# A change to a kernel

A Trainium2 kernel in raw Bass. Each change is traced through the code before it is run; then its result is given, and at the end why.

## The inputs

From the reference program:

~~~python
kernel_name = 'mk_decoder_postln_d1_seqx_r8_53f84c'
~~~

The reference program's inputs, by name, type and shape:

~~~text
x: float32 [32, 128, 128]
ctx_512: float32 [32, 128, 64]
L0_attn_w_qkv: float32 [192, 128]
L0_attn_w_out: float32 [128, 64]
L0_attn_b_out: float32 [128]
L0_xattn_Wq: float32 [128, 128]
L0_xattn_bq: float32 [128]
L0_xattn_Wk: float32 [64, 128]
L0_xattn_bk: float32 [128]
L0_xattn_Wv: float32 [64, 128]
L0_xattn_bv: float32 [128]
L0_xattn_Wo: float32 [128, 128]
L0_xattn_bo: float32 [128]
L0_ffn_clip_x: float32 [1]
L0_ffn_clip_down: float32 [1]
L0_ffn_w_gate: float32 [352, 128]
L0_ffn_w_up: float32 [352, 128]
L0_ffn_w_down: float32 [128, 352]
~~~

## The kernel

This version passes the check below. Parts that the changes do not touch are left out, as marked.

~~~python
from contextlib import ExitStack
import concourse.bass as bass
from concourse import mybir
ALU = mybir.AluOpType
ACT = mybir.ActivationFunctionType
F32 = mybir.dt.float32
F16 = mybir.dt.float16
BF16 = mybir.dt.bfloat16
X = mybir.AxisListType.X
XY = mybir.AxisListType.XY
P = 128
SEQS = 32
B = 4
GROUPS = SEQS // B
N = B * P
INNER = 64
CTX = 64
HEADS = 16
D_K = 8
STRIPS = 4
HB = HEADS // STRIPS
BANKS = B * STRIPS
FF = 352
RC = 3
ROWS = [min(P, FF - P * r) for r in range(RC)]
EPS = 1e-5
QMAX = 127.0
MAGIC = 12582912.0
NEG = -3.0e38
MAX_HI = 256.0
SELF_SCALE = INNER ** -0.5
CROSS_SCALE = D_K ** -0.5
STACK = 3 * STRIPS * 16
PLACED = HB * 16
SLOTS = BANKS
LOAD_AT, XB_AT, XT_AT, XT_OUT_AT = 0, 0, 0, 1
QP_AT, QP_OUT_AT = 2, 3
SIM_AT, SIM_MAX_AT, PROBS_AT = 4, 5, 6
SPLIT_AT = 4
V1_AT, V1_OUT_AT = 6, 7
CT_AT, CT_OUT_AT = 8, 9
PT_AT, PT_OUT_AT = 9, 10
K_AT, K_HI_AT, K_LO_AT = 10, 11, 11
ATT_AT, Y1_AT, LN1_AT, X1_AT, X1B_AT = 11, (12, 13), 14, 16, 17
V_AT, V_OUT_AT = 13, 14
X1T_AT, X1T_OUT_AT = 17, 18
Q_AT, Q_HI_AT, Q_LO_AT = 19, 20, 21
KBD_AT = (19, 20, 24, 25)
Q2_AT = 27
P1_AT = 26
MAX_AT = P1_AT + 1
MSP_AT, MT_AT, MT_OUT_AT, PLACE_AT = (34, 42), (35, 43), (36, 44), 37
P2_AT = 42
PV_AT = P2_AT + 2
OTS_AT, OT_AT, NORM_AT = PV_AT + STRIPS, PV_AT + STRIPS + 1, PV_AT + STRIPS + 2
CNT_AT, CNT_OUT_AT = 71, 72
O_AT, Y2_AT, STATS2_AT, LN2_AT, AMAX_AT = 79, 80, 81, 82, 86
END = SLOTS * (GROUPS - 1) + AMAX_AT + 1
KBD_ZERO_AT = (5, 20, 30)
FFN_WEIGHTS_AT = (13, 22)
KST_SET = 12
KCONST_SET, BV_SET, WOUT_SET, WQK_SET, WVO_SET = 6, 7, 8, 9, 10
WKV_SET, VX_SET, BO_SET = 14, 20, 21
SCALE_X, SCALE_H = 6, 11
def build(nc, x, ctx_in, w_qkv, w_out, b_out, wq, bq, wk, bk, wv, bv, wo, bo, clip_x, clip_down,
          w_gate, w_up, w_down, out):
    with ExitStack() as ctx:
        def sb(name, shape, dt=F32):
            return ctx.enter_context(nc.sbuf_tensor(name, shape, dt))
        def pb(name, shape):
            return ctx.enter_context(nc.psum_tensor(name, shape, F32))
        def sem(name):
            return ctx.enter_context(nc.semaphore(name))
# ... lines 74 to 81 left out
        mhalf = sb("mhalf", [P, B])
# ... lines 83 to 114 left out
        sig = sb("sig", [1, 2])
# ... lines 116 to 130 left out
        mv1 = sb("mv1", [P, B, 2])
        ln1 = sb("ln1", [P, 4, B])
# ... lines 133 to 143 left out
        q2 = [sb(f"q2_{i}", [P, HB, N], F16) for i in range(2)]
# ... lines 145 to 155 left out
        y2 = sb("y2", [P, B, P])
        st2 = sb("st2", [P, B, 6])
        mv2 = sb("mv2", [P, B, 2])
        ln2 = sb("ln2", [P, 4, B])
        xres = sb("xres", [P, GROUPS, B, P])
# ... lines 161 to 163 left out
        OT = pb("OT", [P, N])
        G = [pb(f"G{i}", [P, N]) for i in range(3)]
# ... lines 166 to 170 left out
        pool_set = sem("pool_set")
# ... lines 172 to 196 left out
        ln1_step = sem("ln1_step")
# ... lines 198 to 231 left out
        pe_o = sem("pe_o")
        y2_done = sem("y2_done")
        st2_done = sem("st2_done")
        mv2_done = sem("mv2_done")
        ln2_step = sem("ln2_step")
        x2_done = sem("x2_done")
        def due(slot, at):
            g, rest = divmod(slot - at, SLOTS)
            return g if rest == 0 and 0 <= g < GROUPS else None
        def place_maxima(engine, g, half):
            engine.wait_ge(mt_done, 2 * g + half + 1)
            engine.wait_ge(q_copied[g % 2], 16 * (g // 2 + 1))
            cols = slice(half * N // 2, (half + 1) * N // 2)
            for hb in range(HB):
                engine.dma_start(q2[g % 2][3:P:16, hb, cols], m_t[8 * hb:8 * hb + 8, cols]).then_inc(m_placed[half], 16)
        def bank_due(slot, at):
            g, k = divmod(slot - at, SLOTS)
            return (g, k) if 0 <= g < GROUPS else (None, None)
        def up_to(engine, s, n, total):
            n = min(n, total)
            if n > 0:
                engine.wait_ge(s, n)
        amax_done = sem("amax_done")
        out_done = sem("out_done")
        clip_e = sb("clip_e", [1, 2])
        clip_1 = sb("clip_1", [1, 2])
# ... lines 258 to 261 left out
        scol = sb("scol", [P, 2, 2])
        wgu_c = sb("wgu_c", [P, 2 * RC])
        wds_c = sb("wds_c", [P, P])
        xq_a, xq_b = ([q1[i][:].rearrange("p g n -> p (g n)").bitcast(F32)[:, N * k:N * (k + 1)].rearrange("p (b d) -> p b d", b=B)
                       for i in range(2)] for k in range(2))
        xq_t = sb("xq_t", [P, GROUPS, N], BF16)
        gate = [sb(f"gate{i}", [P, N]) for i in range(3)]
        up = [sb(f"up{i}", [P, N]) for i in range(2)]
        vx_flat = vx_all[:].rearrange("p r b h e -> p (r b h e)")
        ha = [vx_flat[:, RC * N * i:RC * N * (i + 1)].rearrange("p (r n) -> p r n", r=RC) for i in range(2)]
        hq = [vx_flat[:, 2 * RC * N:3 * RC * N].bitcast(BF16)[:, RC * N * i:RC * N * (i + 1)].rearrange("p (r n) -> p r n", r=RC) for i in range(2)]
        z = [vx_flat[:, (3 * RC + i) * N:(3 * RC + i + 1) * N].rearrange("p (b d) -> p b d", b=B) for i in range(2)]
        y3 = [q2[i][:].rearrange("p g n -> p (g n)").bitcast(F32)[:, 0:N].rearrange("p (b d) -> p b d", b=B) for i in range(2)]
        st3 = sb("st3", [P, B, 6])
        mv3 = sb("mv3", [P, B, 2])
        ln3 = sb("ln3", [P, 4, B])
        GATE = [S1[:, 0, :], S1[:, 1, :], OT[:]]
        UP = [G[0][:], G[1][:], G[2][:]]
        fw_step = sem("fw_step")
        fw_pe = sem("fw_pe")
        fw_done = sem("fw_done")
        sc_step = sem("sc_step")
        sc_pe = sem("sc_pe")
        xqa_done = sem("xqa_done")
        xqb_done = sem("xqb_done")
        pe_xq = sem("pe_xq")
        xq_done = sem("xq_done")
        pe_gu = sem("pe_gu")
        gate_done = sem("gate_done")
        up_done = sem("up_done")
        h01_done = sem("h01_done")
        h2_done = sem("h2_done")
# ... lines 294 to 298 left out
        pe_down = sem("pe_down")
        z_done = sem("z_done")
        y3_done = sem("y3_done")
        st3_done = sem("st3_done")
        mv3_done = sem("mv3_done")
        ln3_step = sem("ln3_step")
        out_ready = sem("out_ready")
        stored = [sem(f"stored{i}") for i in range(2)]
        def ffn_weights_vector(dve):
            n = [0]
            def step(instruction):
                n[0] += 1
                instruction.then_inc(fw_step, 1)
                dve.wait_ge(fw_step, n[0])
# ... lines 313 to 326 left out
        def ffn_weights_tensor(pe):
            pe.wait_ge(fw_step, 12)
            pe.wait_ge(dve_set, BO_SET)
            for c in range(2 * RC):
                nc.tensor.transpose(S2[:, c // 4, P * (c % 4):P * (c % 4) + P], wgu[:, c, :], ident[:])
            for r in range(RC):
                nc.tensor.transpose(OT[0:ROWS[r], P * r:P * r + P], wd_sb[:, P * r:P * r + ROWS[r]], ident[:])
            nc.tensor.matmul(OT[:, P * RC:P * RC + P], ones[:], wd_diag[:], start=True, stop=True).then_inc(fw_pe, 1)
        def ffn_weights_scalar(act):
            act.wait_ge(fw_pe, 1)
            nc.scalar.activation(wgu_t[:, 0:4, :], S2[:, 0, :].rearrange("p (c i) -> p c i", c=4), ACT.Copy, bias=-MAGIC).then_inc(fw_done, 1)
            nc.scalar.activation(wgu_t[:, 4:6, :], S2[:, 1, 0:2 * P].rearrange("p (c i) -> p c i", c=2), ACT.Copy, bias=-MAGIC).then_inc(fw_done, 1)
            nc.scalar.activation(wd_t[:, 0:2, :], OT[:, 0:2 * P].rearrange("p (c i) -> p c i", c=2), ACT.Copy, bias=-MAGIC).then_inc(fw_done, 1)
            nc.scalar.activation(wd_t[0:ROWS[2], 2, :], OT[0:ROWS[2], 2 * P:3 * P], ACT.Copy, bias=-MAGIC).then_inc(fw_done, 1)
            nc.scalar.activation(wds_b[:], OT[:, 3 * P:4 * P], ACT.Copy).then_inc(fw_done, 1)
            nc.scalar.activation(clip_e[:], clips[:], ACT.Exp, scale=-1.0).then_inc(fw_done, 1)
        def ffn_sync(sp):
            for c in range(GROUPS):
                sp.wait_ge(out_ready, B * (c + 1))
                sp.dma_start(out[B * c:B * c + B].rearrange("b s d -> s b d"), z[c % 2]).then_inc(stored[c % 2], 16)
            for i in range(2):
                sp.wait_ge(stored[i], 16 * GROUPS // 2)
        def ffn_pool(pool):
            pool.wait_ge(x2_done, B * GROUPS)
            nc.gpsimd.memset(hid[ROWS[2]:P, :, 2, :], 0.0).then_inc(pool_set, 1)
            for c in range(GROUPS):
                n = RC * c + 2
                pool.wait_ge(gate_done, n + 1)
                pool.wait_ge(up_done, c + 1)
                nc.gpsimd.tensor_tensor(hid[0:ROWS[2], c, 2, :], up[c % 2][0:ROWS[2], :], gate[n % 3][0:ROWS[2], :], ALU.mult).then_inc(h2_done, 1)
            def quantise_2(c):
                pool.wait_ge(hb_done, c + 1)
                up_to(pool, pe_down, c - 1, GROUPS)
                nc.gpsimd.tensor_scalar(hq[c % 2][:, 2, :], ha[c % 2][:, 2, :], 1.0, -MAGIC, ALU.mult, ALU.add).then_inc(hq2_done, 1)
            quantise_2(0)
            for c in range(GROUPS):
                if c + 1 < GROUPS:
                    quantise_2(c + 1)
                pool.wait_ge(z_done, c + 1)
                up_to(pool, out_ready, B * (c - 1), B * GROUPS)
                nc.gpsimd.tensor_tensor(y3[c % 2], z[c % 2], xres[:, c], ALU.add).then_inc(y3_done, 1)
                pool.wait_ge(mv3_done, B * (c + 1))
                up_to(pool, out_ready, B * c, B * GROUPS)
                nc.gpsimd.tensor_scalar(ln3[:, 0, :], mv3[:, :, 1], EPS, None, ALU.add).then_inc(ln3_step, 1)
                pool.wait_ge(ln3_step, 4 * c + 1)
                nc.gpsimd.tensor_tensor(ln3[:, 1, :], ln3[:, 0, :], mhalf[:], ALU.pow).then_inc(ln3_step, 1)
                pool.wait_ge(ln3_step, 4 * c + 2)
                nc.gpsimd.tensor_tensor(ln3[:, 2, :], mv3[:, :, 0], ln3[:, 1, :], ALU.mult).then_inc(ln3_step, 1)
                pool.wait_ge(ln3_step, 4 * c + 3)
                nc.gpsimd.tensor_scalar(ln3[:, 3, :], ln3[:, 2, :], -1.0, 0.0, ALU.mult, ALU.add).then_inc(ln3_step, 1)
        def ffn_scalar(act):
            def input_out(g):
                act.wait_ge(pe_xq, g + 1)
                nc.scalar.activation(xq_t[:, g, :], S2[:, g % 2, :], ACT.Copy, bias=-MAGIC).then_inc(xq_done, 1)
            input_out(0)
            for c in range(GROUPS):
                if c + 1 < GROUPS:
                    input_out(c + 1)
                for r in range(RC):
                    n, m = RC * c + r, ROWS[r]
                    act.wait_ge(pe_gu, n + 1)
                    if n == 0:
                        act.wait_ge(sc_step, SCALE_X)
                    if c >= 1:
                        if r < 2:
                            act.wait_ge(h01_done, 2 * (c - 1) + r + 1)
                        else:
                            act.wait_ge(h2_done, c)
                    nc.scalar.activation(gate[n % 3][0:m, :], GATE[n % 3][0:m, :], ACT.Silu, scale=wgu_c[0:m, r:r + 1]).then_inc(gate_done, 1)
                    if r == 2:
                        up_to(act, h2_done, c - 1, GROUPS)
                        nc.scalar.activation(up[c % 2][0:m, :], UP[n % 3][0:m, :], ACT.Copy, scale=wgu_c[0:m, RC + r:RC + r + 1]).then_inc(up_done, 1)
            def quantise(c):
                if c == 0:
                    act.wait_ge(sc_step, SCALE_H)
                    act.wait_ge(pool_set, KST_SET + 1)
                    act.wait_ge(h2_done, GROUPS)
                up_to(act, hq_done, c - 1, GROUPS)
                up_to(act, hq2_done, c - 1, GROUPS)
                nc.scalar.activation(ha[c % 2][:], hid[:, c], ACT.Copy, bias=MAGIC, scale=scol[:, 1, 1:2]).then_inc(ha_done, 1)
            def norm(c):
                act.wait_ge(ln3_step, 4 * (c + 1))
                for b in range(B):
                    nc.scalar.activation(z[c % 2][:, b, :], y3[c % 2][:, b, :], ACT.Identity, bias=ln3[:, 3, b:b + 1],
                                         scale=ln3[:, 1, b:b + 1]).then_inc(out_ready, 1)
            quantise(0)
            quantise(1)
            for c in range(GROUPS):
                if c + 2 < GROUPS:
                    quantise(c + 2)
                norm(c)
        def ffn_tensor(pe):
            def scale_of(i):
                pe.wait_ge(sc_step, (1, SCALE_X + 1)[i])
                nc.tensor.transpose(S2[0:1, 1, 0:P], pmax[:, i:i + 1], ident[:]).then_inc(sc_pe, 1)
                pe.wait_ge(sc_step, (4, SCALE_X + 4)[i])
                nc.tensor.matmul(S2[:, 1, P:P + 2], ones[0:1, :], srow[0:1, i, :], start=True, stop=True).then_inc(sc_pe, 1)
            def input_in(g):
                pe.wait_ge(xqb_done, g + 1)
                up_to(pe, xq_done, g - 1, GROUPS)
                for b in range(B):
                    last = nc.tensor.transpose(S2[:, g % 2, P * b:P * b + P], xq_b[g % 2][:, b, :], ident[:])
                last.then_inc(pe_xq, 1)
            pe.wait_ge(exp_done, BANKS * GROUPS)
            scale_of(0)
            pe.wait_ge(fw_done, 6)
            pe.wait_ge(sc_step, SCALE_X)
            input_in(0)
            for c in range(GROUPS):
                if c + 1 < GROUPS:
                    input_in(c + 1)
                pe.wait_ge(xq_done, c + 1)
                for r in range(RC):
                    n, m = RC * c + r, ROWS[r]
                    up_to(pe, gate_done, n - 2, RC * GROUPS)
                    if c >= 1:
                        if r < 2:
                            pe.wait_ge(h01_done, 2 * (c - 1) + r + 1)
                        else:
                            pe.wait_ge(up_done, c)
                    nc.tensor.matmul(GATE[n % 3][0:m, :], wgu_t[:, r, 0:m], xq_t[:, c, :], start=True, stop=True)
                    nc.tensor.matmul(UP[n % 3][0:m, :], wgu_t[:, RC + r, 0:m], xq_t[:, c, :], start=True, stop=True).then_inc(pe_gu, 1)
            scale_of(1)
            for c in range(GROUPS):
                pe.wait_ge(hq_done, c + 1)
                pe.wait_ge(hq2_done, c + 1)
                if c == 0:
                    pe.wait_ge(h01_done, 2 * GROUPS)
                up_to(pe, z_done, c - 1, GROUPS)
                for b in range(B):
                    for r in range(RC):
                        last = nc.tensor.matmul(G[c % 2][:, P * b:P * b + P], hq[c % 2][0:ROWS[r], r, P * b:P * b + P], wd_t[0:ROWS[r], r, :],
                                                start=(r == 0), stop=(r == RC - 1))
                last.then_inc(pe_down, 1)
        def ffn_vector(dve):
            n = [0]
            def step(instruction):
                n[0] += 1
                instruction.then_inc(sc_step, 1)
                dve.wait_ge(sc_step, n[0])
            def scale_of(i, values):
                step(nc.vector.tensor_reduce(pmax[:, i:i + 1], values, X, ALU.max))
                dve.wait_ge(sc_pe, 2 * i + 1)
                step(nc.vector.tensor_reduce(gmax[:, i:i + 1], S2[0:1, 1, 0:P], X, ALU.max))
                step(nc.vector.tensor_scalar(srow[:, i, 0:1], gmax[:, i:i + 1], sig[:, i:i + 1], None, ALU.mult))
                step(nc.vector.reciprocal(srow[:, i, 1:2], srow[:, i, 0:1]))
                dve.wait_ge(sc_pe, 2 * i + 2)
                step(nc.vector.tensor_copy(scol[:, i, :], S2[:, 1, P:P + 2]))
            dve.wait_ge(fw_done, 6)
            nc.vector.tensor_scalar(clip_1[:], clip_e[:], 1.0, None, ALU.add).then_inc(fw_step, 1)
            dve.wait_ge(fw_step, 14)
            nc.vector.reciprocal(clip_e[:], clip_1[:]).then_inc(fw_step, 1)
            dve.wait_ge(fw_step, 15)
            nc.vector.tensor_scalar(sig[:], clip_e[:], 1.0 / QMAX, None, ALU.mult).then_inc(fw_step, 1)
            dve.wait_ge(fw_step, 16)
            dve.wait_ge(amax_done, GROUPS)
            scale_of(0, amax2[:])
            step(nc.vector.tensor_scalar(wgu_c[:], wgu_s[:], scol[:, 0, 0:1], None, ALU.mult))
            def quantise_input(g):
                up_to(dve, xqb_done, g - 1, GROUPS)
                nc.vector.tensor_scalar(xq_a[g % 2], xres[:, g], scol[:, 0, 1:2], QMAX, ALU.mult, ALU.min).then_inc(xqa_done, 1)
                dve.wait_ge(xqa_done, g + 1)
                up_to(dve, pe_xq, g - 1, GROUPS)
                nc.vector.tensor_scalar(xq_b[g % 2], xq_a[g % 2], -QMAX - 1.0, MAGIC, ALU.max, ALU.add).then_inc(xqb_done, 1)
            quantise_input(0)
            quantise_input(1)
            for c in range(GROUPS):
                if c + 2 < GROUPS:
                    quantise_input(c + 2)
                for r in range(RC):
                    k = RC * c + r
                    if r < 2:
                        dve.wait_ge(gate_done, k + 1)
                        nc.vector.scalar_tensor_tensor(hid[:, c, r, :], UP[k % 3], wgu_c[:, RC + r:RC + r + 1], gate[k % 3][:],
                                                       ALU.mult, ALU.mult).then_inc(h01_done, 1)
                        dve.wait_ge(h01_done, 2 * c + r + 1)
                        nc.vector.tensor_reduce(hmax[:, k:k + 1], hid[:, c, r, :], X, ALU.max, apply_absolute_value=True).then_inc(hmax_done, 1)
                    elif c >= 1:
                        dve.wait_ge(h2_done, c)
# ... lines 506 to 512 left out
            step(nc.vector.tensor_scalar(wds_c[:], wds_b[:], scol[:, 1, 0:1], None, ALU.mult))
            def quantise(c):
                dve.wait_ge(ha_done, c + 1)
                nc.vector.tensor_scalar(ha[c % 2][:], ha[c % 2][:], MAGIC + QMAX, MAGIC - QMAX - 1.0, ALU.min, ALU.max).then_inc(hb_done, 1)
                dve.wait_ge(hb_done, c + 1)
                up_to(dve, pe_down, c - 1, GROUPS)
                nc.vector.tensor_scalar(hq[c % 2][:, 0:2, :], ha[c % 2][:, 0:2, :], -MAGIC, None, ALU.add).then_inc(hq_done, 1)
            quantise(0)
            for c in range(GROUPS):
                if c + 1 < GROUPS:
                    quantise(c + 1)
                dve.wait_ge(pe_down, c + 1)
                if c >= 2:
                    dve.wait_ge(stored[c % 2], 16 * (c // 2))
                nc.vector.tensor_tensor(z[c % 2], G[c % 2][:].rearrange("p (b d) -> p b d", b=B),
                                        wds_c[:].unsqueeze(1).broadcast_to([P, B, P]), ALU.mult).then_inc(z_done, 1)
                dve.wait_ge(y3_done, c + 1)
                if c >= 1:
                    dve.wait_ge(ln3_step, 4 * c)
                for b in range(B):
                    nc.vector.bn_stats(st3[:, b, :], y3[c % 2][:, b, :]).then_inc(st3_done, 1)
                for b in range(B):
                    dve.wait_ge(st3_done, B * c + b + 1)
                    nc.vector.bn_aggr(mv3[:, b, :], st3[:, b, :]).then_inc(mv3_done, 1)
        block = ctx.enter_context(nc.Block())
        @block.sync
        def _(sp):
            def load_x(t):
                up_to(sp, pe_xt, t - 1, GROUPS)
                up_to(sp, xb_done, t - 1, GROUPS)
                sp.dma_start(xt[t % 2][:], x[B * t:B * t + B].rearrange("b s d -> s b d")).then_inc(x_loaded[t % 2], 16)
            def load_ctx(t):
                up_to(sp, cs_done, t - 1, GROUPS)
                sp.dma_start(ct[t % 2][:], ctx_in[B * t:B * t + B].rearrange("b s d -> s b d")).then_inc(c_loaded[t % 2], 16)
            load_x(0)
            sp.dma_start(wqkv_sb[:], w_qkv.rearrange("(a e) d -> e a d", a=3)).then_inc(w_first, 16)
            sp.dma_start(wout_sb[:], w_out).then_inc(w_first, 16)
            load_ctx(0)
            for slot in range(END):
                t = due(slot, LOAD_AT)
                if t is not None and t + 1 < GROUPS:
                    load_x(t + 1)
                    load_ctx(t + 1)
                t = due(slot, K_HI_AT)
                if t is not None:
                    sp.wait_ge(kh_done, t + 1)
                    up_to(sp, kbd_done, STRIPS * t, STRIPS * GROUPS)
                    if t == 0:
                        sp.wait_ge(pool_set, KST_SET)
                    for s, part in ((0, k_hi), (2, k_hi), (1, k_lo)):
                        if s == 2 and due(slot, K_HI_AT + 2 * SLOTS) is not None:
                            place_maxima(sp, t - 2, 1)
                        if s == 1:
                            sp.wait_ge(km_done, t + 1)
                        for g in range(HB):
                            sp.dma_start(kst[s:P:4, g, :], part[32 * g:32 * g + 32, :]).then_inc(k_stacked, 16)
                t = due(slot, K_HI_AT + 2 * SLOTS)
                if t is not None and t + 2 >= GROUPS:
                    place_maxima(sp, t, 1)
                t = due(slot, Q_HI_AT)
                if t is not None:
                    sp.wait_ge(qh_done, t + 1)
                    up_to(sp, s1_filled, BANKS * (t - 1), BANKS * GROUPS)
                    if t >= 2:
                        sp.wait_ge(q_copied[t % 2], 16 * (t // 2))
                    if t == 0:
                        sp.wait_ge(pool_set, KST_SET)
                    for s, part in enumerate((q_hi, q_hi, q_lo)):
                        if s == 2:
                            sp.wait_ge(qm_done, t + 1)
                        for g in range(HB):
                            sp.dma_start(q1[t % 2][s:P:4, g, :], part[32 * g:32 * g + 32, :]).then_inc(q_stacked[t % 2], 16)
                t = due(slot, Q2_AT)
                if t is not None:
                    sp.wait_ge(q_stacked[t % 2], STACK * (t // 2 + 1))
                    up_to(sp, s2_filled, BANKS * (t - 1), BANKS * GROUPS)
                    sp.dma_start(q2[t % 2][:], q1[t % 2][:]).then_inc(q_copied[t % 2], 16)
            ffn_sync(sp)
        @block.gpsimd
        def _(pool):
            nc.gpsimd.memset(ident[:], 0.0).then_inc(pool_set, 1)
            nc.gpsimd.memset(maskf[:], 0.0).then_inc(pool_set, 1)
            nc.gpsimd.memset(kcol[:], 0.0).then_inc(pool_set, 1)
            pool.wait_ge(pool_set, 3)
            nc.gpsimd.affine_select(out=ident[:], in_=ident[:], compare_op=ALU.not_equal, fill=1.0, base=0,
                                    pattern=[[-1, P]], channel_multiplier=1).then_inc(pool_set, 1)
            nc.gpsimd.affine_select(out=maskf[:], in_=maskf[:], compare_op=ALU.is_ge, fill=NEG, base=0,
                                    pattern=[[-1, P]], channel_multiplier=1).then_inc(pool_set, 1)
            for k, (row, fill) in enumerate(((3, MAX_HI), (19, 1.0))):
                nc.gpsimd.affine_select(out=kcol[:, k, :], in_=kcol[:, k, :], compare_op=ALU.not_equal, fill=fill,
                                        base=-row, pattern=[[-32, 4]], channel_multiplier=1).then_inc(pool_set, 1)
            nc.gpsimd.memset(mhalf[:], -0.5).then_inc(pool_set, 1)
            def split_ctx(t):
                pool.wait_ge(c_loaded[t % 2], 16 * (t // 2 + 1))
                up_to(pool, pe_ct, t - 1, GROUPS)
                hi, lo = cs[t % 2][:, :, 0, :], cs[t % 2][:, :, 1, :]
                nc.gpsimd.tensor_scalar(hi, ct[t % 2][:], 1.0, 0.0, ALU.mult, ALU.add).then_inc(cs_step, 1)
                pool.wait_ge(cs_step, t + 1)
                nc.gpsimd.tensor_tensor(lo, ct[t % 2][:], hi, ALU.subtract).then_inc(cs_done, 1)
            def norm_factors(step, base, mv, ln):
                nc.gpsimd.tensor_scalar(ln[:, 0, :], mv[:, :, 1], EPS, None, ALU.add).then_inc(step, 1)
                pool.wait_ge(step, base + 1)
                nc.gpsimd.tensor_tensor(ln[:, 1, :], ln[:, 0, :], mhalf[:], ALU.pow).then_inc(step, 1)
                pool.wait_ge(step, base + 2)
                nc.gpsimd.tensor_tensor(ln[:, 2, :], mv[:, :, 0], ln[:, 1, :], ALU.mult).then_inc(step, 1)
                pool.wait_ge(step, base + 3)
                nc.gpsimd.tensor_scalar(ln[:, 3, :], ln[:, 2, :], -1.0, 0.0, ALU.mult, ALU.add).then_inc(step, 1)
            pool.wait_ge(dve_set, KCONST_SET)
            nc.gpsimd.memset(kst[:], 0.0).then_inc(pool_set, 1)
            pool.wait_ge(pool_set, 9)
            nc.gpsimd.tensor_scalar(kst[:], kst[:], 1.0, kconst[:, 0:1], ALU.mult, ALU.add).then_inc(pool_set, 1)
            for q in q1:
                nc.gpsimd.memset(q[:], 0.0).then_inc(pool_set, 1)
            for slot in range(END):
                t = due(slot, XB_AT)
                if t is not None:
# ... lines 629 to 631 left out
                    up_to(pool, y1_done, B * t, B * GROUPS)
                    nc.gpsimd.tensor_tensor(xb[:], xt[t % 2][:], bout_b[:].unsqueeze(1).broadcast_to([P, B, P]), ALU.add).then_inc(xb_done, 1)
                if slot in KBD_ZERO_AT:
                    nc.gpsimd.memset(kbd[KBD_ZERO_AT.index(slot)], 0.0).then_inc(kbd_zero, 1)
                t = due(slot, X1B_AT)
                if t is not None:
                    pool.wait_ge(x1_done, 2 * (t + 1))
                    pool.wait_ge(x1h_done, 2 * (t + 1))
                    if t == 0:
                        pool.wait_ge(dve_set, BO_SET)
                    nc.gpsimd.tensor_tensor(xres[:, t], x1[:], bo_b[:].unsqueeze(1).broadcast_to([P, B, P]), ALU.add).then_inc(x1b_done, 1)
                t = due(slot, SPLIT_AT)
                if t is not None:
                    split_ctx(t)
                t = due(slot, PLACE_AT)
                if t is not None:
                    place_maxima(pool, t, 0)
                t = due(slot, LN1_AT)
                if t is not None:
                    pool.wait_ge(mv1_done, B * (t + 1))
                    up_to(pool, x1_done, 2 * t, 2 * GROUPS)
                    norm_factors(ln1_step, 4 * t, mv1, ln1)
                    pool.wait_ge(ln1_step, 4 * t + 4)
                    up_to(pool, pe_x1t, t, GROUPS)
                    for b in (2, 3):
                        nc.gpsimd.tensor_scalar(x1[:, b, :], y1[:, b, :], ln1[:, 1, b:b + 1], ln1[:, 3, b:b + 1],
                                                ALU.mult, ALU.add).then_inc(x1h_done, 1)
                t = due(slot, LN2_AT)
                if t is not None:
                    pool.wait_ge(mv2_done, B * (t + 1))
                    up_to(pool, x2_done, B * t, B * GROUPS)
                    norm_factors(ln2_step, 4 * t, mv2, ln2)
                    pool.wait_ge(ln2_step, 4 * t + 4)
                    for b in range(B):
                        nc.gpsimd.tensor_scalar(xres[:, t, b, :], y2[:, b, :], ln2[:, 1, b:b + 1], ln2[:, 3, b:b + 1],
                                                ALU.mult, ALU.add).then_inc(x2_done, 1)
            ffn_pool(pool)
        @block.scalar
        def _(act):
            act.dma_start(bout_b[:], b_out.unsqueeze(0).broadcast_to([P, P])).then_inc(w_first, 16)
            act.dma_start(wk2[0:CTX, :], wk).then_inc(w_cross, 16)
            act.dma_start(wk2[CTX:P, :], wk).then_inc(w_cross, 16)
# ... lines 674 to 676 left out
            act.dma_start(wo_sb[:], wo).then_inc(w_cross, 16)
            act.dma_start(bq_c[:], bq.unsqueeze(1)).then_inc(w_cross, 16)
            act.dma_start(bk_c[:], bk.unsqueeze(1)).then_inc(w_cross, 16)
            act.dma_start(bv_c[:], bv.unsqueeze(1)).then_inc(w_cross, 16)
            act.dma_start(bo_b[:], bo.unsqueeze(0).broadcast_to([P, P])).then_inc(w_cross, 16)
            act.dma_start(clips[:, 0:1], clip_x.unsqueeze(0)).then_inc(w_ffn, 16)
            act.dma_start(clips[:, 1:2], clip_down.unsqueeze(0)).then_inc(w_ffn, 16)
            for k, w in enumerate((w_gate, w_up)):
                act.dma_start(wgu[:, RC * k:RC * k + 2, :], w[0:2 * P, :].rearrange("(r p) d -> p r d", p=P)).then_inc(w_ffn, 16)
                act.dma_start(wgu[0:ROWS[2], RC * k + 2, :], w[2 * P:FF, :]).then_inc(w_ffn, 16)
            act.dma_start(wd_sb[:], w_down).then_inc(w_ffn, 16)
            def copy_out(dst, src, done):
                nc.scalar.activation(dst, src, ACT.Copy).then_inc(done, 1)
            for slot in range(END):
# ... lines 691 to 751 left out
                if t is not None:
                    act.wait_ge(pe_q, t + 1)
                    if t >= 1:
                        act.wait_ge(q_stacked[(t - 1) % 2], STACK * ((t - 1) // 2 + 1))
                    nc.scalar.activation(q_hi[:], G[2][:], ACT.Identity, bias=bq_c[:, 0:1]).then_inc(qh_done, 1)
                for half in range(2):
                    t = due(slot, MT_OUT_AT[half])
                    if t is not None:
                        act.wait_ge(pe_mt, 2 * t + half + 1)
                        if t >= 1:
                            act.wait_ge(m_placed[half], PLACED * t)
                        cols = slice(half * N // 2, (half + 1) * N // 2)
                        copy_out(m_t[:, cols], G[0][0:2 * HEADS, 0:N // 2].bitcast(F16)[:, cols], mt_done)
                t = due(slot, CNT_OUT_AT)
                if t is not None:
                    act.wait_ge(pe_cnt, t + 1)
                    up_to(act, pe_o, t, GROUPS)
                    copy_out(cn_t[:], G[0][:], cnt_done)
                if slot == FFN_WEIGHTS_AT[1]:
                    ffn_weights_scalar(act)
                t, k = bank_due(slot, P2_AT)
                if t is not None:
                    n = BANKS * t + k
                    act.wait_ge(s2_filled, n + 1)
                    up_to(act, pv_done, n - 3, BANKS * GROUPS)
                    nc.scalar.activation(ex[n % 4][:], S2[:, n % 2, :], ACT.Exp, scale=CROSS_SCALE).then_inc(exp_done, 1)
            ffn_scalar(act)
        @block.tensor
        def _(pe):
            pe.wait_ge(w_first, 48)
            pe.wait_ge(pool_set, 8)
            nc.tensor.matmul(S1[:, 0, 0:P], wqkv_sb[:, 0, :], wqkv_sb[:, 1, :], start=True, stop=True).then_inc(pe_set, 1)
            nc.tensor.transpose(S1[0:INNER, 1, 0:P], wout_sb[:], ident[:]).then_inc(pe_set, 1)
# ... lines 785 to 789 left out
            def transpose4(bank, src, done):
                for b in range(B):
                    last = nc.tensor.transpose(bank[:, P * b:P * b + P], src(b), ident[:])
                last.then_inc(done, 1)
            def product4(bank, lhs, rhs, done):
                for b in range(B):
                    last = nc.tensor.matmul(bank[:, P * b:P * b + P], lhs(b), rhs(b), start=True, stop=True)
                last.then_inc(done, 1)
# ... lines 798 to 805 left out
            def bank_free(i, slot):
                before = [(at + SLOTS * min((slot - 1 - at) // SLOTS, GROUPS - 1), at, done, per, first)
                          for at, done, per, first in users[i] if at < slot]
                if before:
                    when, at, done, per, first = max(before, key=lambda user: user[0])
                    pe.wait_ge(done, per * ((when - at) // SLOTS) + first)
# ... lines 812 to 947 left out
        def _(dve):
# ... lines 949 to 971 left out
            def stats(src, st, mv, y_sem, st_sem, mv_sem, n, sequences=range(B)):
                for b in sequences:
                    dve.wait_ge(y_sem, B * n + b + 1)
                    nc.vector.bn_stats(st[:, b, :], src[:, b, :]).then_inc(st_sem, 1)
                for b in sequences:
                    dve.wait_ge(st_sem, B * n + b + 1)
                    nc.vector.bn_aggr(mv[:, b, :], st[:, b, :]).then_inc(mv_sem, 1)
            for slot in range(END):
# ... lines 980 to 1030 left out
                for b in range(B):
                    t = due(slot, NORM_AT + STRIPS * b)
                    if t is not None:
# ... lines 1034 to 1036 left out
                        up_to(dve, norm_done, n, B * GROUPS)
                        nc.vector.reciprocal(rden[:], ot[:, :, :, D_K]).then_inc(rden_done, 1)
                        dve.wait_ge(rden_done, n + 1)
                        up_to(dve, pe_cnt, t - 1, GROUPS)
                        nc.vector.tensor_tensor(cn[t % 2][:, b, :].rearrange("p (g j d) -> p j g d", g=HB, j=STRIPS), ot[:, :, :, 0:D_K],
                                                rden[:].unsqueeze(3).broadcast_to([P, STRIPS, HB, D_K]), ALU.mult).then_inc(norm_done, 1)
                t = due(slot, Y2_AT)
                if t is not None:
                    dve.wait_ge(pe_o, t + 1)
                    dve.wait_ge(x1b_done, t + 1)
                    up_to(dve, x2_done, B * t, B * GROUPS)
                    for b in range(B):
                        nc.vector.tensor_tensor(y2[:, b, :], G[0][:, P * b:P * b + P], xres[:, t, b, :], ALU.add).then_inc(y2_done, 1)
                t = due(slot, STATS2_AT)
                if t is not None:
                    stats(y2, st2, mv2, y2_done, st2_done, mv2_done, t)
                t = due(slot, AMAX_AT)
                if t is not None:
                    dve.wait_ge(x2_done, B * (t + 1))
                    nc.vector.tensor_reduce(amax2[:, t:t + 1], xres[:, t], XY, ALU.max, apply_absolute_value=True).then_inc(amax_done, 1)
                for j in range(STRIPS):
                    t = due(slot, KBD_AT[j])
                    if t is not None:
                        dve.wait_ge(k_stacked, STACK * (t + 1))
                        if t < 3:
                            dve.wait_ge(kbd_zero, t + 1)
                        up_to(dve, s2_filled, BANKS * (t - 2), BANKS * GROUPS)
                        rows = slice(32 * j, 32 * j + 32)
                        nc.vector.tensor_copy(kbd[t % 3][rows, :, :, j, :].rearrange("p g b k -> p (g b) k"),
                                              kst[rows].rearrange("p g (b k) -> p (g b) k", b=B)).then_inc(kbd_done, 1)
                if slot == 2:
                    dve.wait_ge(pe_set, 4)
                    nc.vector.tensor_tensor(bo_b[:], bo_b[:], S2[:, 1, 0:P], ALU.add).then_inc(dve_set, 1)
            ffn_vector(dve)
_INS = ["x", "ctx_512", "L0_attn_w_qkv", "L0_attn_w_out", "L0_attn_b_out", "L0_xattn_Wq", "L0_xattn_bq", "L0_xattn_Wk",
        "L0_xattn_bk", "L0_xattn_Wv", "L0_xattn_bv", "L0_xattn_Wo", "L0_xattn_bo", "L0_ffn_clip_x", "L0_ffn_clip_down",
        "L0_ffn_w_gate", "L0_ffn_w_up", "L0_ffn_w_down"]
def kernel(**inputs):
# ... lines 1075 to 1080 left out
    for name in _INS:
        a = _np.ascontiguousarray(inputs[name])
        arrays[f"in_{name}_dram"] = a
        args.append(nc.dram_tensor(f"in_{name}_dram", a.shape, _mybir.dt.from_np(a.dtype), kind="ExternalInput").ap())
    args.append(nc.dram_tensor("out_dram", (32, 128, 128), _mybir.dt.float32, kind="ExternalOutput").ap())
# ... lines 1086 to 1089 left out
~~~

## The check

Each version is built for the chip and then run in the instruction-level simulator with its race detector on. The run must end, and the outputs must be finite and agree with the reference within bounds. A version can fail by a data race, a semaphore race, a deadlock, NaN or inf, wrong values, a read of memory that it has not written, or a refusal by the build. The simulator fills memory that was never written with NaN and refuses most reads of bytes that still belong to an earlier tile. The race detector takes semaphore waits and drains, with what follows from them, as order. Queue order serves between TensorE's matmuls and transposes, except in the row-tile case below; on another engine it does not order a compute instruction's write after an earlier compute instruction's read, whatever the distance. It also counts as data races, when nothing orders them, two engines on one PSUM bank and 32-partition quadrant, reads included; two matmuls from different row tiles of one tiling mode into one bank and quadrant; and two Pool instructions in which different Q7 cores both read or both write the same 16 partitions, the cores being counted from each operand's start partition. A wait on an engine's compute instruction covers its earlier compute instructions. Most reads of SBUF or PSUM bytes last written under another tensor's name are refused, padding included.

## Change 1, to the kernel above

~~~diff
--- before.py
+++ after.py
@@ -54,9 +54,11 @@
 PV_AT = P2_AT + 2
 OTS_AT, OT_AT, NORM_AT = PV_AT + STRIPS, PV_AT + STRIPS + 1, PV_AT + STRIPS + 2
 CNT_AT, CNT_OUT_AT = 71, 72
-O_AT, Y2_AT, STATS2_AT, LN2_AT, AMAX_AT = 79, 80, 81, 82, 86
+O_AT, Y2_AT, STATS2_AT, LN2_AT, AMAX_AT = 79, 80, 81, 82, 98
+X2_AT = 84
 END = SLOTS * (GROUPS - 1) + AMAX_AT + 1
 KBD_ZERO_AT = (5, 20, 30)
+SIGMOID_AT = 33
 FFN_WEIGHTS_AT = (13, 22)
 KST_SET = 12
 KCONST_SET, BV_SET, WOUT_SET, WQK_SET, WVO_SET = 6, 7, 8, 9, 10
@@ -235,9 +237,18 @@
         mv2_done = sem("mv2_done")
         ln2_step = sem("ln2_step")
         x2_done = sem("x2_done")
+        x2h_done = sem("x2h_done")
         def due(slot, at):
             g, rest = divmod(slot - at, SLOTS)
             return g if rest == 0 and 0 <= g < GROUPS else None
+        def norm_factors(pool, step, base, mv, ln):
+            nc.gpsimd.tensor_scalar(ln[:, 0, :], mv[:, :, 1], EPS, None, ALU.add).then_inc(step, 1)
+            pool.wait_ge(step, base + 1)
+            nc.gpsimd.tensor_tensor(ln[:, 1, :], ln[:, 0, :], mhalf[:], ALU.pow).then_inc(step, 1)
+            pool.wait_ge(step, base + 2)
+            nc.gpsimd.tensor_tensor(ln[:, 2, :], mv[:, :, 0], ln[:, 1, :], ALU.mult).then_inc(step, 1)
+            pool.wait_ge(step, base + 3)
+            nc.gpsimd.tensor_scalar(ln[:, 3, :], ln[:, 2, :], -1.0, 0.0, ALU.mult, ALU.add).then_inc(step, 1)
         def place_maxima(engine, g, half):
             engine.wait_ge(mt_done, 2 * g + half + 1)
             engine.wait_ge(q_copied[g % 2], 16 * (g // 2 + 1))
@@ -270,8 +281,10 @@
         vx_flat = vx_all[:].rearrange("p r b h e -> p (r b h e)")
         ha = [vx_flat[:, RC * N * i:RC * N * (i + 1)].rearrange("p (r n) -> p r n", r=RC) for i in range(2)]
         hq = [vx_flat[:, 2 * RC * N:3 * RC * N].bitcast(BF16)[:, RC * N * i:RC * N * (i + 1)].rearrange("p (r n) -> p r n", r=RC) for i in range(2)]
+        ob = xq_a
         z = [vx_flat[:, (3 * RC + i) * N:(3 * RC + i + 1) * N].rearrange("p (b d) -> p b d", b=B) for i in range(2)]
-        y3 = [q2[i][:].rearrange("p g n -> p (g n)").bitcast(F32)[:, 0:N].rearrange("p (b d) -> p b d", b=B) for i in range(2)]
+        y3 = [q2[i // 2][:].rearrange("p g n -> p (g n)").bitcast(F32)[:, N * (i % 2):N * (i % 2 + 1)].rearrange("p (b d) -> p b d", b=B)
+              for i in range(4)]
         st3 = sb("st3", [P, B, 6])
         mv3 = sb("mv3", [P, B, 2])
         ln3 = sb("ln3", [P, 4, B])
@@ -284,6 +297,7 @@
         sc_pe = sem("sc_pe")
         xqa_done = sem("xqa_done")
         xqb_done = sem("xqb_done")
+        xqp_step = sem("xqp_step")
         pe_xq = sem("pe_xq")
         xq_done = sem("xq_done")
         pe_gu = sem("pe_gu")
@@ -343,13 +357,27 @@
         def ffn_sync(sp):
             for c in range(GROUPS):
                 sp.wait_ge(out_ready, B * (c + 1))
-                sp.dma_start(out[B * c:B * c + B].rearrange("b s d -> s b d"), z[c % 2]).then_inc(stored[c % 2], 16)
+                sp.dma_start(out[B * c:B * c + B].rearrange("b s d -> s b d"), ob[c % 2]).then_inc(stored[c % 2], 16)
             for i in range(2):
                 sp.wait_ge(stored[i], 16 * GROUPS // 2)
         def ffn_pool(pool):
-            pool.wait_ge(x2_done, B * GROUPS)
+            pool.wait_ge(x2_done, 2 * GROUPS)
+            pool.wait_ge(x2h_done, 2 * GROUPS)
             nc.gpsimd.memset(hid[ROWS[2]:P, :, 2, :], 0.0).then_inc(pool_set, 1)
+            def quantise_input(g):
+                if g == 2:
+                    pool.wait_ge(sc_step, SCALE_X)
+                    pool.wait_ge(pool_set, KST_SET + 1)
+                    pool.wait_ge(xqb_done, 2)
+                if g > 2:
+                    pool.wait_ge(xqp_step, 2 * (g - 2))
+                nc.gpsimd.tensor_scalar(xq_a[g % 2], xres[:, g], scol[:, 0, 1:2], QMAX, ALU.mult, ALU.min).then_inc(xqp_step, 1)
+                pool.wait_ge(xqp_step, 2 * (g - 2) + 1)
+                pool.wait_ge(pe_xq, g - 1)
+                nc.gpsimd.tensor_scalar(xq_b[g % 2], xq_a[g % 2], -QMAX - 1.0, MAGIC, ALU.max, ALU.add).then_inc(xqp_step, 1)
             for c in range(GROUPS):
+                if c + 2 < GROUPS:
+                    quantise_input(c + 2)
                 n = RC * c + 2
                 pool.wait_ge(gate_done, n + 1)
                 pool.wait_ge(up_done, c + 1)
@@ -359,21 +387,19 @@
                 up_to(pool, pe_down, c - 1, GROUPS)
                 nc.gpsimd.tensor_scalar(hq[c % 2][:, 2, :], ha[c % 2][:, 2, :], 1.0, -MAGIC, ALU.mult, ALU.add).then_inc(hq2_done, 1)
             quantise_2(0)
-            for c in range(GROUPS):
-                if c + 1 < GROUPS:
-                    quantise_2(c + 1)
-                pool.wait_ge(z_done, c + 1)
-                up_to(pool, out_ready, B * (c - 1), B * GROUPS)
-                nc.gpsimd.tensor_tensor(y3[c % 2], z[c % 2], xres[:, c], ALU.add).then_inc(y3_done, 1)
-                pool.wait_ge(mv3_done, B * (c + 1))
-                up_to(pool, out_ready, B * c, B * GROUPS)
-                nc.gpsimd.tensor_scalar(ln3[:, 0, :], mv3[:, :, 1], EPS, None, ALU.add).then_inc(ln3_step, 1)
-                pool.wait_ge(ln3_step, 4 * c + 1)
-                nc.gpsimd.tensor_tensor(ln3[:, 1, :], ln3[:, 0, :], mhalf[:], ALU.pow).then_inc(ln3_step, 1)
-                pool.wait_ge(ln3_step, 4 * c + 2)
-                nc.gpsimd.tensor_tensor(ln3[:, 2, :], mv3[:, :, 0], ln3[:, 1, :], ALU.mult).then_inc(ln3_step, 1)
-                pool.wait_ge(ln3_step, 4 * c + 3)
-                nc.gpsimd.tensor_scalar(ln3[:, 3, :], ln3[:, 2, :], -1.0, 0.0, ALU.mult, ALU.add).then_inc(ln3_step, 1)
+            for i in range(GROUPS + 1):
+                if i + 1 < GROUPS:
+                    quantise_2(i + 1)
+                if i < GROUPS:
+                    c = i
+                    pool.wait_ge(z_done, c + 1)
+                    up_to(pool, out_ready, B * (c - 3), B * GROUPS)
+                    nc.gpsimd.tensor_tensor(y3[c % 4], z[c % 2], xres[:, c], ALU.add).then_inc(y3_done, 1)
+                if i >= 1:
+                    c = i - 1
+                    pool.wait_ge(mv3_done, B * (c + 1))
+                    up_to(pool, out_ready, B * c, B * GROUPS)
+                    norm_factors(pool, ln3_step, 4 * c, mv3, ln3)
         def ffn_scalar(act):
             def input_out(g):
                 act.wait_ge(pe_xq, g + 1)
@@ -406,15 +432,18 @@
                 nc.scalar.activation(ha[c % 2][:], hid[:, c], ACT.Copy, bias=MAGIC, scale=scol[:, 1, 1:2]).then_inc(ha_done, 1)
             def norm(c):
                 act.wait_ge(ln3_step, 4 * (c + 1))
+                if c >= 2:
+                    act.wait_ge(stored[c % 2], 16 * (c // 2))
                 for b in range(B):
-                    nc.scalar.activation(z[c % 2][:, b, :], y3[c % 2][:, b, :], ACT.Identity, bias=ln3[:, 3, b:b + 1],
+                    nc.scalar.activation(ob[c % 2][:, b, :], y3[c % 4][:, b, :], ACT.Identity, bias=ln3[:, 3, b:b + 1],
                                          scale=ln3[:, 1, b:b + 1]).then_inc(out_ready, 1)
             quantise(0)
             quantise(1)
-            for c in range(GROUPS):
-                if c + 2 < GROUPS:
-                    quantise(c + 2)
-                norm(c)
+            for i in range(GROUPS + 1):
+                if i + 2 < GROUPS:
+                    quantise(i + 2)
+                if i >= 1:
+                    norm(i - 1)
         def ffn_tensor(pe):
             def scale_of(i):
                 pe.wait_ge(sc_step, (1, SCALE_X + 1)[i])
@@ -422,7 +451,10 @@
                 pe.wait_ge(sc_step, (4, SCALE_X + 4)[i])
                 nc.tensor.matmul(S2[:, 1, P:P + 2], ones[0:1, :], srow[0:1, i, :], start=True, stop=True).then_inc(sc_pe, 1)
             def input_in(g):
-                pe.wait_ge(xqb_done, g + 1)
+                if g < 2:
+                    pe.wait_ge(xqb_done, g + 1)
+                else:
+                    pe.wait_ge(xqp_step, 2 * (g - 1))
                 up_to(pe, xq_done, g - 1, GROUPS)
                 for b in range(B):
                     last = nc.tensor.transpose(S2[:, g % 2, P * b:P * b + P], xq_b[g % 2][:, b, :], ident[:])
@@ -472,13 +504,6 @@
                 step(nc.vector.reciprocal(srow[:, i, 1:2], srow[:, i, 0:1]))
                 dve.wait_ge(sc_pe, 2 * i + 2)
                 step(nc.vector.tensor_copy(scol[:, i, :], S2[:, 1, P:P + 2]))
-            dve.wait_ge(fw_done, 6)
-            nc.vector.tensor_scalar(clip_1[:], clip_e[:], 1.0, None, ALU.add).then_inc(fw_step, 1)
-            dve.wait_ge(fw_step, 14)
-            nc.vector.reciprocal(clip_e[:], clip_1[:]).then_inc(fw_step, 1)
-            dve.wait_ge(fw_step, 15)
-            nc.vector.tensor_scalar(sig[:], clip_e[:], 1.0 / QMAX, None, ALU.mult).then_inc(fw_step, 1)
-            dve.wait_ge(fw_step, 16)
             dve.wait_ge(amax_done, GROUPS)
             scale_of(0, amax2[:])
             step(nc.vector.tensor_scalar(wgu_c[:], wgu_s[:], scol[:, 0, 0:1], None, ALU.mult))
@@ -491,8 +516,6 @@
             quantise_input(0)
             quantise_input(1)
             for c in range(GROUPS):
-                if c + 2 < GROUPS:
-                    quantise_input(c + 2)
                 for r in range(RC):
                     k = RC * c + r
                     if r < 2:
@@ -518,22 +541,25 @@
                 up_to(dve, pe_down, c - 1, GROUPS)
                 nc.vector.tensor_scalar(hq[c % 2][:, 0:2, :], ha[c % 2][:, 0:2, :], -MAGIC, None, ALU.add).then_inc(hq_done, 1)
             quantise(0)
-            for c in range(GROUPS):
-                if c + 1 < GROUPS:
-                    quantise(c + 1)
-                dve.wait_ge(pe_down, c + 1)
-                if c >= 2:
-                    dve.wait_ge(stored[c % 2], 16 * (c // 2))
-                nc.vector.tensor_tensor(z[c % 2], G[c % 2][:].rearrange("p (b d) -> p b d", b=B),
-                                        wds_c[:].unsqueeze(1).broadcast_to([P, B, P]), ALU.mult).then_inc(z_done, 1)
-                dve.wait_ge(y3_done, c + 1)
-                if c >= 1:
-                    dve.wait_ge(ln3_step, 4 * c)
-                for b in range(B):
-                    nc.vector.bn_stats(st3[:, b, :], y3[c % 2][:, b, :]).then_inc(st3_done, 1)
-                for b in range(B):
-                    dve.wait_ge(st3_done, B * c + b + 1)
-                    nc.vector.bn_aggr(mv3[:, b, :], st3[:, b, :]).then_inc(mv3_done, 1)
+            for i in range(GROUPS + 1):
+                if i + 1 < GROUPS:
+                    quantise(i + 1)
+                if i >= 1:
+                    c = i - 1
+                    dve.wait_ge(y3_done, c + 1)
+                    if c >= 1:
+                        dve.wait_ge(ln3_step, 4 * c)
+                    for b in range(B):
+                        nc.vector.bn_stats(st3[:, b, :], y3[c % 4][:, b, :]).then_inc(st3_done, 1)
+                    for b in range(B):
+                        dve.wait_ge(st3_done, B * c + b + 1)
+                        nc.vector.bn_aggr(mv3[:, b, :], st3[:, b, :]).then_inc(mv3_done, 1)
+                if i < GROUPS:
+                    c = i
+                    dve.wait_ge(pe_down, c + 1)
+                    up_to(dve, y3_done, c - 1, GROUPS)
+                    nc.vector.tensor_tensor(z[c % 2], G[c % 2][:].rearrange("p (b d) -> p b d", b=B),
+                                            wds_c[:].unsqueeze(1).broadcast_to([P, B, P]), ALU.mult).then_inc(z_done, 1)
         block = ctx.enter_context(nc.Block())
         @block.sync
         def _(sp):
@@ -609,14 +635,6 @@
                 nc.gpsimd.tensor_scalar(hi, ct[t % 2][:], 1.0, 0.0, ALU.mult, ALU.add).then_inc(cs_step, 1)
                 pool.wait_ge(cs_step, t + 1)
                 nc.gpsimd.tensor_tensor(lo, ct[t % 2][:], hi, ALU.subtract).then_inc(cs_done, 1)
-            def norm_factors(step, base, mv, ln):
-                nc.gpsimd.tensor_scalar(ln[:, 0, :], mv[:, :, 1], EPS, None, ALU.add).then_inc(step, 1)
-                pool.wait_ge(step, base + 1)
-                nc.gpsimd.tensor_tensor(ln[:, 1, :], ln[:, 0, :], mhalf[:], ALU.pow).then_inc(step, 1)
-                pool.wait_ge(step, base + 2)
-                nc.gpsimd.tensor_tensor(ln[:, 2, :], mv[:, :, 0], ln[:, 1, :], ALU.mult).then_inc(step, 1)
-                pool.wait_ge(step, base + 3)
-                nc.gpsimd.tensor_scalar(ln[:, 3, :], ln[:, 2, :], -1.0, 0.0, ALU.mult, ALU.add).then_inc(step, 1)
             pool.wait_ge(dve_set, KCONST_SET)
             nc.gpsimd.memset(kst[:], 0.0).then_inc(pool_set, 1)
             pool.wait_ge(pool_set, 9)
@@ -650,7 +668,7 @@
                 if t is not None:
                     pool.wait_ge(mv1_done, B * (t + 1))
                     up_to(pool, x1_done, 2 * t, 2 * GROUPS)
-                    norm_factors(ln1_step, 4 * t, mv1, ln1)
+                    norm_factors(pool, ln1_step, 4 * t, mv1, ln1)
                     pool.wait_ge(ln1_step, 4 * t + 4)
                     up_to(pool, pe_x1t, t, GROUPS)
                     for b in (2, 3):
@@ -659,12 +677,12 @@
                 t = due(slot, LN2_AT)
                 if t is not None:
                     pool.wait_ge(mv2_done, B * (t + 1))
-                    up_to(pool, x2_done, B * t, B * GROUPS)
-                    norm_factors(ln2_step, 4 * t, mv2, ln2)
+                    up_to(pool, x2_done, 2 * t, 2 * GROUPS)
+                    norm_factors(pool, ln2_step, 4 * t, mv2, ln2)
                     pool.wait_ge(ln2_step, 4 * t + 4)
-                    for b in range(B):
+                    for b in (2, 3):
                         nc.gpsimd.tensor_scalar(xres[:, t, b, :], y2[:, b, :], ln2[:, 1, b:b + 1], ln2[:, 3, b:b + 1],
-                                                ALU.mult, ALU.add).then_inc(x2_done, 1)
+                                                ALU.mult, ALU.add).then_inc(x2h_done, 1)
             ffn_pool(pool)
         @block.scalar
         def _(act):
@@ -762,6 +780,12 @@
                             act.wait_ge(m_placed[half], PLACED * t)
                         cols = slice(half * N // 2, (half + 1) * N // 2)
                         copy_out(m_t[:, cols], G[0][0:2 * HEADS, 0:N // 2].bitcast(F16)[:, cols], mt_done)
+                t = due(slot, X2_AT)
+                if t is not None:
+                    act.wait_ge(ln2_step, 4 * (t + 1))
+                    for b in (0, 1):
+                        nc.scalar.activation(xres[:, t, b, :], y2[:, b, :], ACT.Identity, bias=ln2[:, 3, b:b + 1],
+                                             scale=ln2[:, 1, b:b + 1]).then_inc(x2_done, 1)
                 t = due(slot, CNT_OUT_AT)
                 if t is not None:
                     act.wait_ge(pe_cnt, t + 1)
@@ -1044,7 +1068,8 @@
                 if t is not None:
                     dve.wait_ge(pe_o, t + 1)
                     dve.wait_ge(x1b_done, t + 1)
-                    up_to(dve, x2_done, B * t, B * GROUPS)
+                    up_to(dve, x2_done, 2 * t, 2 * GROUPS)
+                    up_to(dve, x2h_done, 2 * t, 2 * GROUPS)
                     for b in range(B):
                         nc.vector.tensor_tensor(y2[:, b, :], G[0][:, P * b:P * b + P], xres[:, t, b, :], ALU.add).then_inc(y2_done, 1)
                 t = due(slot, STATS2_AT)
@@ -1052,7 +1077,8 @@
                     stats(y2, st2, mv2, y2_done, st2_done, mv2_done, t)
                 t = due(slot, AMAX_AT)
                 if t is not None:
-                    dve.wait_ge(x2_done, B * (t + 1))
+                    dve.wait_ge(x2_done, 2 * (t + 1))
+                    dve.wait_ge(x2h_done, 2 * (t + 1))
                     nc.vector.tensor_reduce(amax2[:, t:t + 1], xres[:, t], XY, ALU.max, apply_absolute_value=True).then_inc(amax_done, 1)
                 for j in range(STRIPS):
                     t = due(slot, KBD_AT[j])
@@ -1064,6 +1090,14 @@
                         rows = slice(32 * j, 32 * j + 32)
                         nc.vector.tensor_copy(kbd[t % 3][rows, :, :, j, :].rearrange("p g b k -> p (g b) k"),
                                               kst[rows].rearrange("p g (b k) -> p (g b) k", b=B)).then_inc(kbd_done, 1)
+                if slot == SIGMOID_AT:
+                    dve.wait_ge(fw_done, 6)
+                    nc.vector.tensor_scalar(clip_1[:], clip_e[:], 1.0, None, ALU.add).then_inc(fw_step, 1)
+                    dve.wait_ge(fw_step, 14)
+                    nc.vector.reciprocal(clip_e[:], clip_1[:]).then_inc(fw_step, 1)
+                    dve.wait_ge(fw_step, 15)
+                    nc.vector.tensor_scalar(sig[:], clip_e[:], 1.0 / QMAX, None, ALU.mult).then_inc(fw_step, 1)
+                    dve.wait_ge(fw_step, 16)
                 if slot == 2:
                     dve.wait_ge(pe_set, 4)
                     nc.vector.tensor_tensor(bo_b[:], bo_b[:], S2[:, 1, 0:P], ALU.add).then_inc(dve_set, 1)
~~~

### Trace

1. Hunks in order.
- Constants: AMAX_AT 86→98, new X2_AT 84 and SIGMOID_AT 33; END becomes 112+99 = 211.
- New semaphore `x2h_done`; `norm_factors` moves up and takes `pool`.
- `ob = xq_a` (first half of each q1); `y3` becomes four buffers in q2; new semaphore `xqp_step`.
- `ffn_sync` stores from `ob`.
- `ffn_pool`: waits on both x2 semaphores; quantises inputs 2..7; y3 and norm factors are skewed by one trip.
- `ffn_scalar`: `norm` writes `ob`, waits `stored`, and runs one trip later.
- `ffn_tensor`: `input_in` waits `xqp_step` for g >= 2.
- `ffn_vector`: sigmoid removed, inputs 2..7 removed, last loop skewed; z waits `y3_done`.
- Pool LN2 writes only b = 2, 3 of xres; ACT writes b = 0, 1 at X2_AT; Y2 and AMAX waits changed.
- DVE does the sigmoid in slot 33.

2. Slots. AMAX for t falls at 98+16t, at most 210, inside END 211. In the added slots 199 to 210, `due` and `bank_due` return None for g >= 8, so the printed bodies stay idle. Their hidden neighbours cannot be inspected.

3. LN2 split, RAW. Does ACT read y2 and ln2 after their writers? `act.wait_ge(ln2_step, 4 * (t + 1))` at t=0 needs 4, the fourth Pool step, which writes ln2[:,3]; earlier steps are covered. Pool had waited `mv2_done` B(t+1), and DVE reached that after `y2_done`. The overwritten xres[:,t] was read by DVE's y2 adds, which precede the same statistics. Pool's b = 2, 3 come after `ln2_step` 4t+4. Both engines write disjoint b of xres. Closed by those waits.

4. LN2 split, WAR. Pool overwrites ln2 at t after `up_to(pool, x2_done, 2 * t, ...)`, which covers ACT alone. Are Pool's own reads of ln2 for b = 2, 3 at t-1 ordered, given that queue order does not order a write after a read? DVE's Y2 of t waits `x2h_done` 2t before the y2 writes, and Pool's wait on `mv2_done` B(t+1) follows those. At t=1: x2h_done 2, then y2, then mv2_done 8, then the write. The chain closes it. y2 itself is rewritten after both semaphores reach 2t. For mv2, x2_done 2t implies ln2_step 4t, hence Pool's mv2 reads are complete.

5. Does ACT's wait in slot 84+16t make a cycle? It needs Pool slot 82, DVE 80 and 81, PE 79, and ACT's own slot 72 copy. Y2 of t+1 at slot 96+16t waits on ACT slot 84+16t. Pool's other visible waits before slot 82 (`mt_done`, `x1_done`, `y1_done` among them) lead to earlier ACT slots. AMAX at 98 waits 2(t+1) on both, produced at 84 and 82. No printed backward edge. Lines 691 to 751 and 812 to 947 are unseen.

6. Sigmoid at slot 33. It waits `fw_done` 6, reached by the sixth activation of `ffn_weights_scalar` in ACT slot 22; that needs `fw_pe`. The clip_e write is that sixth one. The old code also waited `fw_step` 14 after one further increment, so the weights routine supplies 13; its call line is hidden, while FFN_WEIGHTS_AT[0] = 13 places it well before 33. The three steps wait 14, 15, 16, so the RAW and WAR on clip_e and clip_1 are covered, and `sig` is complete before `scale_of(0)`. The removed `fw_done` wait also served wds_b; it still stands earlier on the same queue.

7. Pool input quantisation. DVE makes g = 0, 1. At g = 2 Pool waits sc_step 6 (five steps of scale_of plus wgu_c), pool_set 13 and xqb_done 2. The memset of hid starts at partition 96, so its core count differs from that of full-partition operands; pool_set 13 orders it before xq_a is written, and `x2h_done` 16 orders it after Pool's xres writes. xq_a[0] was read by DVE under xqb_done 1. The first op makes xqp_step 1, the wait for 1 covers RAW, `pe_xq` 1 frees xq_b[0], and the second op makes 2. PE's `input_in(2)` waits 2(2-1) = 2. At g = 5 the waits are 6, 7 and pe_xq 4, and the step ends at 8 = 2(5-1). At g = 7 it ends at 12, PE's number. xres reads are covered by x2_done 16 and x2h_done 16. The tensor_scalar form takes a [P,1] pointer and an immediate with fp32 SBUF operands; Pool already runs such ops with pointers.

8. Does this first FFN loop hang? Pool trip c needs pe_xq c+1, from `input_in(c)` in PE trip c-1. That needs xqp_step 2(c-1), made in Pool trip c-2, and xq_done c-1. At c = 3: input_in(3) needs 4, made by g = 3 in Pool trip 1. PE trip 1's matmuls need up_done and gate_done of the earlier chunk, whose h2_done comes from Pool trip 0. Then h2(3) needs PE trip 3, whose input_in(4) needs xqp_step 6 from Pool trip 2. Each edge goes to an earlier trip or to an earlier step of the same trip. Hidden lines 506 to 512 sit after DVE's `h2_done` c wait and cannot be judged.

9. `ob` in q1. A q1 row is 4·512·2 = 4096 bytes, so two halves of 512 fp32: `ob` takes the first, xq_b the second. norm(c) writes after ln3_step 4(c+1); a wait on a Pool compute instruction covers Pool's earlier compute instructions, so all xq_a accesses by Pool are done, and DVE's through xqb_done 2. For reuse, norm(2) waits stored[0] 16 and norm(7) waits stored[1] 48. The next DMA on that semaphore is issued after out_ready of the same c, so two DMAs never share one count. The Trainium skill's DMA page warns of exactly that sharing; it does not arise.

10. y3 and z. y3[3] is q2[1] columns 512..1023 in fp32, in bounds. Were those bytes still in use by PE's cross scores? Pool waits z_done, which follows pe_down and thus PE's earlier matmuls. y3(4) reuses y3(0) after out_ready 4, the end of norm(0), itself after DVE's statistics. z(2) overwrites z(0) after y3_done 1; z(7) needs 6, which is y3(5). Since norm no longer writes z, dropping the old stored wait leaves no reader uncovered.

11. ln3, mv3, st3. norm_factors(c) waits out_ready 4c, freeing ln3 from ACT. DVE's statistics of c wait ln3_step 4c, after Pool's mv3 reads and the preceding bn_aggr instructions. Correct for c = 0, 1, 7.

12. Skewed loop, trip i = 3. DVE quantise(4) needs ACT quantise(4) in ACT trip 2, after norm(0) in trip 1. norm(0) needs ln3_step 4 from Pool trip 1, which needs z_done 2 (DVE trip 1) and mv3_done 4 (DVE trip 1). DVE stats(2) need y3_done 3 (Pool trip 2, on z_done 3 from DVE trip 2) and ln3_step 8 (Pool trip 2). z(3) needs pe_down 4: hq_done 4 and hq2_done 4, both from trip 2. Pool trip 3 then needs hb_done 5, z_done 4 and mv3_done 12 from DVE trip 3, and out_ready 8 from norm(1), ACT trip 2. At i = 8 only stats(7), norm_factors(7) and norm(7) remain, so all counts end full. No cycle.

13. Weighing. Two semaphores are added and no buffer, so space does not change. The riskiest access is Pool's rewrite of ln2 against its own earlier reads, closed by DVE's `up_to(dve, x2h_done, 2 * t, 2 * GROUPS)`; next is `ob` over xq_a, closed by `act.wait_ge(ln3_step, 4 * (c + 1))`. The forecast is a pass, with the hidden slot code as the remaining doubt.

Verdict before the run: it passes the check (chance of passing: 88 in 100).

### Result

The version passed the check.

## Why change 1 passed

A near version failed with a data race:

~~~text
RaceCondition: Serialization hazard (Pool instruction with Q7 core 0 writing SBUF partitions 96-111 then Pool instruction with Q7 core 6 writing SBUF partitions 96-111): the earlier instruction is Pool instruction #181 and engine Pool is only synchronized with Pool instructions through #180 when the current instruction issues; two Q7 cores both reading, or both writing, the same 16 SBUF partitions at the same time can corrupt data and hang the Pool engine (seen on trn2 hardware). Make the Pool engine wait for the earlier instruction's completion before it issues the current one.
Earlier instruction:
[cut]
~~~

From that version to this one:

~~~diff
--- before.py
+++ after.py
@@ -368,4 +368,5 @@
                 if g == 2:
                     pool.wait_ge(sc_step, SCALE_X)
+                    pool.wait_ge(pool_set, KST_SET + 1)
                     pool.wait_ge(xqb_done, 2)
                 if g > 2:
~~~

The easiest place to break is the order of two Pool instructions. `ROWS[2]` is 352 - 256 = 96, so the memset of `hid[ROWS[2]:P, :, 2, :]` starts at partition 96. Counted from that start, core 0 writes partitions 96-111. The change makes the full-partition `xq_a` tensor_scalar follow it on Pool, and there core 6 writes 96-111.

The added `pool.wait_ge(pool_set, KST_SET + 1)` orders them: twelve earlier increments plus the memset make 13. The near version lacks only this wait. Its message, core 0 then core 6 on 96-111 with Pool synchronized only through #180, fits the memset as #181 and likely the g = 2 write to `xq_a`; the pair itself is cut off. `xqb_done` and `sc_step` come from DVE and do not imply the memset's completion.

The rule comes from the message. The Trainium skill's GPSIMD page agrees that consecutive Pool instructions are no barrier between Q7 cores.

In the earlier kernel the next Pool writes covered `hid[0:ROWS[2], ...]`, partitions 0-95. The first full-partition write, in `quantise_2`, waited `hb_done`, which follows `ha_done` and so ACT's own `act.wait_ge(pool_set, KST_SET + 1)`.

On a chip. No chip run of this version is shown, and a pass in the simulator leaves that open.

The trace in hindsight. Step 7 decided it: the memset starts at 96 and "pool_set 13 orders it before xq_a is written". Step 13 ranked ln2 as riskiest instead; the near run shows that the memset pair needed its own wait.

Step 2 is false where it says "the printed bodies stay idle" in slots 199 to 210: AMAX for t = 7 runs in slot 98 + 112 = 210.

Steps 2, 5, 6 and 8 leaned on left-out lines, and step 9 on a q1 shape not printed. The pass settles in the simulator the doubts over hidden slot code, the count of 13 on `fw_step`, and deadlock.

To carry over. When Pool work is moved next to a Pool instruction whose operand starts at a nonzero partition, count the Q7 cores from each start and check that a wait of Pool's from which the earlier instruction's completion follows, or an explicit drain, stands before another core writes the same 16 partitions (or reads them, where the earlier one read them).
